# A change to a kernel

A Trainium2 kernel in raw Bass. Each change is traced through the code before it is run; then its result is given, and at the end why.

## The inputs

From the reference program:

~~~python
kernel_name = 'mk_rec_standalone_d1_rec_r8_7a23cd'
~~~

The reference program's inputs, by name, type and shape:

~~~text
r_dense_inputs: float32 [2048, 13]
r_sparse_inputs: int32 [2048, 26]
L0_rec_emb_tables: float32 [26, 12500, 64]
L0_rec_bot_W0: float32 [13, 512]
L0_rec_bot_b0: float32 [512]
L0_rec_bot_g0: float32 [512]
L0_rec_bot_beta0: float32 [512]
L0_rec_bot_W1: float32 [512, 256]
L0_rec_bot_b1: float32 [256]
L0_rec_bot_g1: float32 [256]
L0_rec_bot_beta1: float32 [256]
L0_rec_bot_W2: float32 [256, 64]
L0_rec_bot_b2: float32 [64]
L0_rec_bot_g2: float32 [64]
L0_rec_bot_beta2: float32 [64]
L0_rec_top_W0: float32 [415, 512]
L0_rec_top_b0: float32 [512]
L0_rec_top_g0: float32 [512]
L0_rec_top_beta0: float32 [512]
L0_rec_top_W1: float32 [512, 256]
L0_rec_top_b1: float32 [256]
L0_rec_top_g1: float32 [256]
L0_rec_top_beta1: float32 [256]
L0_rec_top_W2: float32 [256, 1]
L0_rec_top_b2: float32 [1]
L0_rec_top_g2: float32 [1]
L0_rec_top_beta2: float32 [1]
~~~

## The kernel

This version passes the check below. Parts that the changes do not touch are left out, as marked.

~~~python
from contextlib import ExitStack
import concourse.bass as bass
from concourse import mybir
F32 = mybir.dt.float32
F32R = mybir.dt.float32r
I32 = mybir.dt.int32
U32 = mybir.dt.uint32
ALU = mybir.AluOpType
ACT = mybir.ActivationFunctionType
P = 128
B = 2048
NF = 26
V = NF + 1
D = 64
VOCAB = 12500
DENSE = 13
H0, H1 = 512, 256
K0, K1 = H0 // P, H1 // P
EPS = 1e-5
QUAD = 32
NQ = P // QUAD
ZC = 7
UNIT = P // 2
PARTS = B // (2 * UNIT)
SLOTS = 3
LOOPS = (PARTS - 1) // SLOTS
LAST = PARTS - 1
LAST_SLOT = LAST % SLOTS
LAST_GROUPS = ((0, 8), (8, 12), (12, 13))
HALF = H0 // 2
TP = NF // 2
GROUP = 4
GROUPS = -(-TP // GROUP)
RX = UNIT // NQ
ZM = NF
CHUNK = 512
CHUNKS = B // CHUNK
CU = CHUNK // UNIT
PW = NF
FIRST_COLS = slice(0, SLOTS * PW)
LATER_COLS = slice(SLOTS * PW, PARTS * PW)
PARAMS = {}
# ... lines 43 to 47 left out
NPARAM = sum(w for _, w in PARAMS.values())
def group_pairs(g):
    return range(g * GROUP, min((g + 1) * GROUP, TP))
def quadrant_columns(q):
    return min(ZC, NF - ZC * q)
def rec_program(nc, idx, table, dense_t, params, identity, bw0, bw1, bw2, tw0x, twx, tw1, out):
    ctx = ExitStack()
    with ctx:
        def sb(name, shape, dt=F32):
            return ctx.enter_context(nc.sbuf_tensor(name, shape, dt))
        def ps(name, shape):
            return ctx.enter_context(nc.psum_tensor(name, shape, F32))
        def sem(name):
            return ctx.enter_context(nc.semaphore(name))
        idx_raw = sb("idx_raw", [P, PARTS * PW], I32)
        idx_neg = sb("idx_neg", [P, PARTS * PW])
        idx_wrapped = sb("idx_wrapped", [P, PARTS * PW])
        idx_clamped = sb("idx_clamped", [P, (PARTS + SLOTS) * PW])
        table_base = sb("table_base", [P, PW], I32)
        stage = sb("stage", [P, SLOTS, PW], U32)
        emb = sb("emb", [P, SLOTS, TP, 2, D])
        emb_last = emb[:, LAST_SLOT, :, :, :].rearrange("p k h d -> p (k h d)").rearrange(
            "p (h k d) -> p h k d", h=2, k=TP)
        TT = sb("TT", [P, 2, UNIT, V])
        Zs = sb("Zs", [P, ZC, 2 * UNIT])
        pre0 = sb("pre0", [P, 2, HALF])
        x_all = sb("x_all", [P, B])
        h0_block = sb("h0_block", [P, 2, CHUNK])
        h0_part = h0_block[:, 0, :].rearrange("p (k b) -> p k b", k=K0)
        hidden0 = {"hi": sb("hidden0_hi", [P, K0, B], F32R), "lo": sb("hidden0_lo", [P, K0, B], F32R)}
        hidden1 = sb("hidden1", [P, K1, B])
        dense_sb = hidden1[0:DENSE, 0, :]
        par = sb("par", [P, NPARAM])
        ident = sb("ident", [P, P])
        bw0_sb = sb("bw0_sb", [DENSE, H0])
        w1_sb = {"bot": sb("bw1_sb", [P, K0, H1]), "top": sb("tw1_sb", [P, K0, H1])}
        w1_scaled = {"hi": sb("w1_hi", [P, K0, H1], F32R), "lo": sb("w1_lo", [P, K0, H1], F32R)}
        bw2_sb = sb("bw2_sb", [P, K1, 2 * D])
        w2_scaled = sb("w2_scaled", [P, K1, 2 * D])
        tw0_sb = sb("tw0_sb", [P, ZC, H0])
        twx_sb = sb("twx_sb", [P, H0])
        stats = {("bot", 0): sb("stats_b0", [P, K0, CHUNKS, 6]), ("bot", 1): sb("stats_b1", [P, K1, CHUNKS, 6]),
                 ("bot", 2): sb("stats_b2", [P, 1, CHUNKS, 6]), ("top", 0): sb("stats_t0", [P, K0, PARTS, 6]),
                 ("top", 1): sb("stats_t1", [P, K1, CHUNKS, 6])}
        norm = {key: sb("norm_%s%d" % key, [P, 10, K0]) for key in
                [(n, l) for n in ("bot", "top") for l in range(3)]}
        moments = {key: sb("moments_%s%d" % key, [P, K0, 2]) for key in stats}
        bias1 = {"bot": sb("bias1_bot", [P, K1]), "top": sb("bias1_top", [P, K1])}
        bias2 = {"bot": sb("bias2_bot", [P, 1]), "top": sb("bias2_top", [P, 1])}
        shift_w1 = sb("shift_w1", [P, H1])
        shift_w2 = sb("shift_w2", [P, K1])
        tw2_rep = sb("tw2_rep", [P, K1, QUAD])
        ones = sb("ones", [P, P])
        idle_operand = sb("idle_operand", [P, CHUNK], mybir.dt.bfloat16)
        eps_col = sb("eps_col", [P, 1])
        mean_of = sb("mean_of", [P, P])
        logits = sb("logits", [P, CHUNK])
        logit_sum = sb("logit_sum", [P, 1])
        neg_mean = sb("neg_mean", [P, 1])
        logit_sq = sb("logit_sq", [P, CHUNK])
        sq_sum = sb("sq_sum", [P, 1])
        prob = sb("prob", [P, UNIT, CU])
        tr_bank = [ps("tr_bank%d" % k, [P, GROUP * P]) for k in range(2)]
        z_bank = [ps("z_bank%d" % k, [P, 512]) for k in range(2)]
        l0_bank = [ps("l0_bank%d" % k, [P, 512]) for k in range(K0)]
        last_tr_bank = [tr_bank[0], tr_bank[1], z_bank[1]]
        out_bank = [bank[:, :] for bank in l0_bank]
        small = tr_bank[1]
        first_idx_loaded = sem("first_idx_loaded")
        idx_loaded = sem("idx_loaded")
        bottom_loaded = sem("bottom_loaded")
        bw1_loaded = sem("bw1_loaded")
        ident_loaded = sem("ident_loaded")
        top_loaded = sem("top_loaded")
        base_ready = sem("base_ready")
        idx_step = sem("idx_step")
        cleared = sem("cleared")
        consts_ready = sem("consts_ready")
        slot_open = sem("slot_open")
        part_started = sem("part_started")
        landed = [[sem("landed%d_%d" % (s, g)) for g in range(GROUPS)] for s in range(SLOTS)]
# ... lines 129 to 132 left out
        z_started = sem("z_started")
        z_done = sem("z_done")
        z_taken_v = sem("z_taken_v")
        z_taken_a = sem("z_taken_a")
        l0_done = sem("l0_done")
        l0_relu = sem("l0_relu")
        top0_stats = sem("top0_stats")
        h0_hi = sem("h0_hi")
        h0_f32 = sem("h0_f32")
        h0_lo = {net: sem("h0_lo_" + net) for net in ("bot", "top")}
        w1_lo = {net: sem("w1_lo_" + net) for net in ("bot", "top")}
        shift_summed = {net: sem("shift_summed_" + net) for net in ("bot", "top")}
        last_transposed = sem("last_transposed")
        last_tt_v = sem("last_tt_v")
        last_tt_a = sem("last_tt_a")
        last_z_done = sem("last_z_done")
        last_taken_v = sem("last_taken_v")
        last_taken_a = sem("last_taken_a")
        last_l0 = sem("last_l0")
        pre0_a = sem("pre0_a")
        pre0_v = sem("pre0_v")
        last_backs = sem("last_backs")
        last_hi = sem("last_hi")
        last_lo = sem("last_lo")
        last_relu_a = sem("last_relu_a")
        last_relu_v = sem("last_relu_v")
        mm_done = {k: sem("mm_done_%s%d" % k) for k in (("bot", 0), ("bot", 1), ("bot", 2), ("top", 1))}
# ... lines 160 to 165 left out
        scaled_v = {k: sem("scaled_v_%s%d" % k) for k in (("bot", 0), ("bot", 1), ("top", 0), ("top", 1))}
        scaled_a = {k: sem("scaled_a_%s%d" % k) for k in (("bot", 0), ("top", 0))}
# ... lines 168 to 176 left out
        prob_ready = sem("prob_ready")
        stored = sem("stored")
        def p_col(net, what, layer):
            at, width = PARAMS[net, what, layer]
            return par[:, at:at + width]
        def layer_width(net, layer):
            return PARAMS[net, "b", layer][1]
        def take_z(copy, bank, h, quadrants, x0=0, x1=RX):
            for j in quadrants:
                src = bank[QUAD * j:QUAD * j + V, x0 * ZM:x1 * ZM].rearrange("p (x c) -> p x c", c=ZM)
                for q in range(NQ):
                    w = quadrant_columns(q)
                    dst = Zs[QUAD * q:QUAD * q + V, 0:w, :].rearrange(
                        "p c (h x j) -> p h x j c", h=2, j=NQ)[:, h, x0:x1, j, :]
                    last = copy(dst, src[:, :, ZC * q:ZC * q + w])
            return last
        def last_blocks(g):
            k0, k1 = LAST_GROUPS[g]
            return [(k, min(k + 2, k1)) for k in range(k0, k1, 2)]
        def last_tt(copy, h, g, f):
            nb, n0 = len(last_blocks(g)), 2 * LAST_GROUPS[g][0]
            src = last_tr_bank[g][f * D:(f + 1) * D, 0:nb * P].rearrange("p (j e b) -> p j e b", j=nb, e=2)
            if g == len(LAST_GROUPS) - 1:
                return copy(TT[0:D, h, :, n0:n0 + 2].rearrange("p b e -> p e b"), src[:, 0, :, :])
            dst = TT[0:D, h, :, n0:n0 + 4 * nb].rearrange("p b (j n) -> p j n b", n=4)
            return copy(dst[:, :, 2 * f:2 * f + 2, :], src)
        def upper_copies(n):
            return n - n // len(LAST_GROUPS)
        def last_columns(h):
            return slice(LAST * 2 * UNIT + h * UNIT, LAST * 2 * UNIT + (h + 1) * UNIT)
        def act_copy(dst, src):
            return nc.scalar.activation(dst, src, ACT.Copy)
        block = ctx.enter_context(nc.Block())
        @block.sync
        def _(sp):
            sp.dma_start(idx_raw[:, FIRST_COLS], idx[:, FIRST_COLS]).then_inc(first_idx_loaded, 16)
            sp.dma_start(idx_raw[:, LATER_COLS], idx[:, LATER_COLS]).then_inc(idx_loaded, 16)
            sp.dma_start(dense_sb[:, :], dense_t).then_inc(bottom_loaded, 16)
            sp.dma_start(bw0_sb[:, :], bw0).then_inc(bottom_loaded, 16)
            sp.dma_start(par[:, :], params).then_inc(bottom_loaded, 16)
            sp.dma_start(w1_sb["bot"][:, :, :], bw1.rearrange("(k p) n -> p k n", p=P)).then_inc(bw1_loaded, 16)
            for dup in range(2):
                sp.dma_start(bw2_sb[:, :, dup * D:(dup + 1) * D],
                             bw2.rearrange("(k p) n -> p k n", p=P)).then_inc(bw1_loaded, 16)
            sp.dma_start(ident[:, :], identity).then_inc(ident_loaded, 16)
            sp.dma_start(tw0_sb[:, :, :], tw0x).then_inc(top_loaded, 16)
            sp.dma_start(twx_sb[:, :], twx).then_inc(top_loaded, 16)
            sp.dma_start(w1_sb["top"][:, :, :], tw1.rearrange("(k p) n -> p k n", p=P)).then_inc(top_loaded, 16)
            sp.wait_ge(prob_ready, 1)
            sp.dma_start(out, prob[0:P:QUAD, :, :].rearrange("p a b -> p (a b)")).then_inc(stored, 16)
            sp.wait_ge(stored, 16)
        @block.gpsimd
        def _(pool):
            for e in range(2):
                pool.iota(table_base[e * UNIT:(e + 1) * UNIT, :], pattern=[[2 * VOCAB, TP], [0, 2]],
                          base=e * VOCAB, channel_multiplier=0).then_inc(base_ready, 1)
            with pool.Fori(0, LOOPS) as it:
                for s in range(SLOTS):
                    pool.wait_ge(slot_open, it * SLOTS + (s + 1))
                    pool.sem_inc(part_started, 1)
                    for k in range(TP):
                        for h in range(2):
                            col = 2 * k + h
                            pool.indirect_dma_start(
                                out=emb[:, s, k, h, :], out_offset=None, in_=table,
                                in_offset=bass.IndirectOffsetOnAxis(ap=stage[:, s, col:col + 1], axis=0),
                            ).then_inc(landed[s][k // GROUP], 16)
            pool.wait_ge(slot_open, PARTS)
            pool.sem_inc(part_started, 1)
            for h in range(2):
                for g, (k0, k1) in enumerate(LAST_GROUPS):
                    for k in range(k0, k1):
                        col = 2 * k + h
                        pool.indirect_dma_start(
                            out=emb_last[:, h, k, :], out_offset=None, in_=table,
                            in_offset=bass.IndirectOffsetOnAxis(ap=stage[:, LAST_SLOT, col:col + 1], axis=0),
                        ).then_inc(landed_last[h][g], 16)
            for n, o in enumerate((0, 2, 1, 3)):
                pool.wait_ge(last_hi, n + 1)
                part = slice(LAST * 2 * UNIT, B)
                pool.tensor_tensor(hidden0["lo"][:, o, part], h0_part[:, o, :], hidden0["hi"][:, o, part],
                                   ALU.subtract).then_inc(last_lo, 1)
        @block.tensor
        def _(pe):
            def keep_clock(n, bank):
                for _ in range(n):
                    nc.tensor.matmul(bank[:, :], idle_operand[:, 0:P], idle_operand[:, :], start=True, stop=True)
            def layer_out(net, layer, k):
                if k >= len(out_bank):
                    pe.wait_ge(relu_done[net, layer], k - len(out_bank) + 1)
                return out_bank[k % len(out_bank)]
            def fold_shift(net, weights, layer, width):
                pe.wait_ge(coef_ready[net, layer], 1)
                shift = norm[net, layer][:, 9, :]
                kn = layer_width(net, layer)
                for o in range(width):
                    for k in range(kn):
                        mm = nc.tensor.matmul(small[:, o:o + 1], weights[:, k, o * P:(o + 1) * P],
                                              shift[:, k:k + 1], start=(k == 0), stop=(k == kn - 1))
                mm.then_inc(fold_done[net, layer], 1)
            def layer1(net):
                order = [(0, scaled_v, 1), (2, scaled_a, 1), (1, scaled_v, 2), (3, scaled_a, 2)]
                pe.wait_ge(h0_lo[net], CHUNKS * K0 if net == "bot" else LAST * K0)
                if net == "top":
                    pe.wait_ge(last_lo, K0)
                for ch in range(CHUNKS):
                    if ch == 1:
                        pe.wait_ge(shift_summed[net], K0)
                        for o in range(K1):
                            fold = nc.tensor.matmul(small[:, o:o + 1], shift_w1[:, o * P:(o + 1) * P],
                                                    ones[:, 0:1], start=True, stop=True)
                        fold.then_inc(fold_done[net, 0], 1)
                    for o in range(K1):
                        bank = layer_out(net, 1, ch * K1 + o)
                        for n, (k, scaled, count) in enumerate(order):
                            if ch == 0 and o == 0:
                                pe.wait_ge(scaled[net, 0], count)
                            for part in ("hi", "lo"):
                                nc.tensor.matmul(bank, w1_scaled["hi"][:, k, o * P:(o + 1) * P],
                                                 hidden0[part][:, k, ch * CHUNK:(ch + 1) * CHUNK],
                                                 start=(n == 0 and part == "hi"), stop=False)
                        for n, (k, _, _) in enumerate(order):
                            if ch == 0 and o == 0:
                                pe.wait_ge(w1_lo[net], n + 1)
                            mm = nc.tensor.matmul(bank, w1_scaled["lo"][:, k, o * P:(o + 1) * P],
                                                  hidden0["hi"][:, k, ch * CHUNK:(ch + 1) * CHUNK],
                                                  start=False, stop=(n == K0 - 1))
                        mm.then_inc(mm_done[net, 1], 1)
# ... lines 305 to 310 left out
            pe.wait_ge(bw1_loaded, 48)
            pe.wait_ge(relu_done["bot", 0], CHUNKS * K0)
            layer1("bot")
            pe.wait_ge(bias_ready["bot", 0], 1)
            fold_shift("bot", bw2_sb, 1, 1)
            pe.wait_ge(scaled_v["bot", 1], 1)
            pe.wait_ge(relu_done["bot", 1], CHUNKS * K1)
            for ch in range(CHUNKS):
                bank = layer_out("bot", 2, ch)
# ... lines 320 to 363 left out
            def last_transposes(h, g):
                pe.wait_ge(landed_last[h][g], (LAST_GROUPS[g][1] - LAST_GROUPS[g][0]) * 16)
                for c, (k, k_end) in enumerate(last_blocks(g)):
                    tr = nc.tensor.transpose(last_tr_bank[g][0:(k_end - k) * D, c * P:(c + 1) * P],
                                             emb_last[:, h, k:k_end, :].rearrange("p k d -> p (k d)"),
                                             ident[:, :])
                tr.then_inc(last_transposed, 1)
            def last_z(h):
                pe.wait_ge(last_tt_v, (h + 1) * len(LAST_GROUPS))
                pe.wait_ge(last_tt_a, upper_copies((h + 1) * len(LAST_GROUPS)))
                pe.wait_ge(tt_x_written, PARTS)
                for y in range(2):
                    for x in range(y * RX // 2, (y + 1) * RX // 2):
                        for j in range(NQ):
                            one = TT[0:D, h, x * NQ + j, :]
                            mm = nc.tensor.matmul(z_bank[y][QUAD * j:QUAD * j + V, x * ZM:(x + 1) * ZM],
                                                  one, one[:, 1:V], start=True, stop=True)
                    mm.then_inc(last_z_done, 1)
            def last_layer0(h, t, columns):
                for c in columns:
                    for f in range(2):
                        acc = l0_bank[t][f * UNIT:(f + 1) * UNIT, 0:P]
                        cols = slice(f * HALF + t * P, f * HALF + (t + 1) * P)
                        if c < 0:
                            mm = nc.tensor.matmul(acc, x_all[:, last_columns(h)], twx_sb[:, cols],
                                                  start=True, stop=False)
                        else:
                            mm = nc.tensor.matmul(acc, Zs[:, c, h * UNIT:(h + 1) * UNIT],
                                                  tw0_sb[:, c, cols], start=False, stop=(c == ZC - 1))
                return mm
            def last_back(h, t, copied, relu):
                pe.wait_ge(copied, h + 1)
                if h > 0:
                    pe.wait_ge(relu, h)
                nc.tensor.transpose(l0_bank[2 + t][:, 0:P], pre0[:, h, t * P:(t + 1) * P],
                                    ident[:, :]).then_inc(last_backs, 1)
            def last_layer0_with_back(h):
                pe.wait_ge(last_taken_v, (h + 1) * 2)
                pe.wait_ge(last_taken_a, (h + 1) * 2)
                last_layer0(h, 0, range(-1, ZC)).then_inc(last_l0, 1)
                last_layer0(h, 1, range(-1, 3))
                last_back(h, 0, pre0_a, last_relu_a)
                last_layer0(h, 1, range(3, ZC)).then_inc(last_l0, 1)
# ... lines 407 to 411 left out
            keep_clock(2, tr_bank[1])
            pe.wait_ge(l0_relu, LAST * K0)
            last_layer0_with_back(0)
            last_transposes(1, 1)
            last_transposes(1, 2)
            last_back(0, 1, pre0_v, last_relu_v)
            keep_clock(1, z_bank[0])
            last_z(1)
            keep_clock(5, tr_bank[1])
            last_layer0_with_back(1)
            last_back(1, 1, pre0_v, last_relu_v)
            keep_clock(15, z_bank[0])
            layer1("top")
            keep_clock(16, z_bank[0])
            pe.wait_ge(scaled_v["top", 1], 1)
            pe.wait_ge(relu_done["top", 1], CHUNKS * K1)
            for k in range(K1):
                for j in range(CHUNKS):
                    mm = nc.tensor.matmul(out_bank[0][QUAD * j:QUAD * (j + 1), :], tw2_rep[:, k, :],
                                          hidden1[:, k, j * CHUNK:(j + 1) * CHUNK],
                                          start=(k == 0), stop=(k == K1 - 1))
                    if (k, j) == (0, CHUNKS - 1):
                        pe.wait_ge(scaled_v["top", 1], 2)
                        pe.wait_ge(bias_ready["top", 0], 1)
# ... lines 436 to 439 left out
            mm.then_inc(logits_done, 1)
            keep_clock(3, z_bank[0])
            pe.wait_ge(logit_summed, 1)
            nc.tensor.matmul(out_bank[1][:, 0:1], mean_of[:, :], logit_sum[:, :],
# ... lines 444 to 448 left out
        def _(act):
            def relu_blocks(net, layer, blocks, dest, bias):
                for n, (o, ch) in enumerate(blocks):
                    act.wait_ge(mm_done[net, layer], n + 1)
                    nc.scalar.activation(dest[:, o, ch * CHUNK:(ch + 1) * CHUNK], out_bank[n % len(out_bank)],
                                         ACT.Relu, bias=bias[:, o:o + 1]).then_inc(relu_done[net, layer], 1)
            def std(net, layer, var, ready, count):
                act.wait_ge(ready, count)
                nc.scalar.activation(norm[net, layer][:, 1, 0:layer_width(net, layer)], var, ACT.Sqrt,
                                     bias=eps_col[:, :]).then_inc(std_ready[net, layer], 1)
            def layer_std(net, layer):
                std(net, layer, moments[net, layer][:, 0:layer_width(net, layer), 1], bn_step[net, layer], 1)
            def layer1(net):
                layer_std(net, 0)
                act.wait_ge(scale_ready[net, 0], 1)
                for k in range(K0 // 2, K0):
                    nc.scalar.activation(w1_scaled["hi"][:, k, :], w1_sb[net][:, k, :], ACT.Copy,
                                         scale=norm[net, 0][:, 8, k:k + 1]).then_inc(scaled_a[net, 0], 1)
                act.wait_ge(bias_ready[net, 0], 1)
                relu_blocks(net, 1, [(o, ch) for ch in range(CHUNKS) for o in range(K1)], hidden1, bias1[net])
            act.wait_ge(bottom_loaded, 48)
            for n in range(CHUNKS * K0):
                ch, o = divmod(n, K0)
                bank, bias = out_bank[n % len(out_bank)], p_col("bot", "b", 0)[:, o:o + 1]
                act.wait_ge(mm_done["bot", 0], n + 1)
                nc.scalar.activation(hidden0["hi"][:, o, ch * CHUNK:(ch + 1) * CHUNK], bank, ACT.Relu,
                                     bias=bias).then_inc(h0_hi, 1)
                if n >= 2:
                    act.wait_ge(h0_lo["bot"], n - 1)
                nc.scalar.activation(h0_block[:, n % 2, :], bank, ACT.Relu,
                                     bias=bias).then_inc(relu_done["bot", 0], 1)
            act.wait_ge(bw1_loaded, 48)
            layer1("bot")
            layer_std("bot", 1)
            act.wait_ge(bias_ready["bot", 1], 1)
            relu_blocks("bot", 2, [(0, ch) for ch in range(CHUNKS)], x_all[:, :].rearrange("p (a b) -> p a b", a=1),
                        bias2["bot"])
            layer_std("bot", 2)
            act.wait_ge(coef_ready["bot", 2], 1)
            nc.scalar.activation(x_all[:, :], x_all[:, :], ACT.Identity, scale=norm["bot", 2][:, 8, 0:1],
                                 bias=norm["bot", 2][:, 9, 0:1]).then_inc(x_ready, 1)
            act.wait_ge(x_ready, 1)
            act.wait_ge(cleared, 1)
            with act.Fori(0, LOOPS) as it:
                for s in range(SLOTS):
                    i = it * SLOTS + s
                    for h in range(2):
                        half = slice(h * D, (h + 1) * D)
                        last = nc.scalar.activation(TT[half, 0, :, NF:V].rearrange("p b v -> p (b v)"),
                                                    x_all[half, bass.ds(i * (2 * UNIT) + h * UNIT, UNIT)],
                                                    ACT.Copy)
                    last.then_inc(tt_x_written, 1)
                    for h in range(2):
                        act.wait_ge(z_done, i * 2 + (h + 1))
                        take_z(act_copy, z_bank[h], h, (2, 3)).then_inc(z_taken_a, 1)
                    for o in range(K0):
                        act.wait_ge(l0_done, i * K0 + (o + 1))
                        nc.scalar.activation(h0_part[:, o, :], l0_bank[o][:, 0:2 * UNIT], ACT.Relu,
                                             bias=p_col("top", "b", 0)[:, o:o + 1]).then_inc(h0_f32, 1)
                        nc.scalar.activation(hidden0["hi"][:, o, bass.ds(i * (2 * UNIT), 2 * UNIT)],
                                             l0_bank[o][:, 0:2 * UNIT], ACT.Relu,
                                             bias=p_col("top", "b", 0)[:, o:o + 1]).then_inc(l0_relu, 1)
            for h in range(2):
                last = nc.scalar.activation(TT[0:D, h, :, NF:V].rearrange("p b v -> p (b v)"),
                                            x_all[0:D, last_columns(h)], ACT.Copy)
            last.then_inc(tt_x_written, 1)
            def last_upper(h, g):
                act.wait_ge(last_transposed, h * len(LAST_GROUPS) + g + 1)
                last_tt(act_copy, h, g, 1).then_inc(last_tt_a, 1)
            for h in range(2):
                for g in range(h, len(LAST_GROUPS) - 1):
                    last_upper(h, g)
                for y in range(2):
                    act.wait_ge(last_z_done, h * 2 + y + 1)
                    take_z(act_copy, z_bank[y], h, (2, 3), y * RX // 2, (y + 1) * RX // 2).then_inc(last_taken_a, 1)
                if h == 0:
                    last_upper(1, 0)
# ... lines 526 to 528 left out
                for f in range(2):
                    last = nc.scalar.activation(h0_part[:, 2 * f, h * UNIT:(h + 1) * UNIT],
                                                l0_bank[2][:, f * UNIT:(f + 1) * UNIT], ACT.Relu,
                                                bias=p_col("top", "b", 0)[:, 2 * f:2 * f + 1])
                last.then_inc(last_relu_a, 1)
            for o, relu in ((0, last_relu_a), (2, last_relu_a), (1, last_relu_v), (3, last_relu_v)):
                act.wait_ge(relu, 2)
                nc.scalar.activation(hidden0["hi"][:, o, LAST * 2 * UNIT:B], h0_part[:, o, :],
                                     ACT.Copy).then_inc(last_hi, 1)
            act.wait_ge(top_loaded, 48)
            layer1("top")
            layer_std("top", 1)
            act.wait_ge(logits_done, 1)
            act.wait_ge(bias_ready["top", 1], 1)
            nc.scalar.activation(logits[:, :], out_bank[0], ACT.Relu, bias=bias2["top"][:, :],
                                 accum_out=logit_sum[:, :]).then_inc(logit_summed, 1)
            act.wait_ge(logit_summed, 1)
            act.wait_ge(mean_ready, 1)
            nc.scalar.activation(logit_sq[:, :], logits[:, :], ACT.Square, bias=neg_mean[:, :],
                                 accum_out=sq_sum[:, :]).then_inc(sq_summed, 1)
            std("top", 2, out_bank[2][:, 0:1], sqmean_done, 1)
            act.wait_ge(coef_ready["top", 2], 1)
            nc.scalar.activation(prob[:, :, :].rearrange("p b u -> p u b"),
                                 logits[:, :].rearrange("p (u b) -> p u b", u=CU), ACT.Sigmoid,
                                 scale=norm["top", 2][:, 8, 0:1],
                                 bias=norm["top", 2][:, 9, 0:1]).then_inc(prob_ready, 1)
        @block.vector
        def _(dve):
            def chain(semaphore, count):
                done = [count]
                def step(ins):
                    done[0] += 1
                    ins.then_inc(semaphore, 1)
                    dve.wait_ge(semaphore, done[0])
                return step
            def block_stats(net, layer, blocks, src):
                for n, (o, ch) in enumerate(blocks):
                    dve.wait_ge(relu_done[net, layer], n + 1)
                    last = nc.vector.bn_stats(stats[net, layer][:, o, ch, :],
                                              src[:, o, ch * CHUNK:(ch + 1) * CHUNK])
                last.then_inc(stats_done[net, layer], 1)
                dve.wait_ge(stats_done[net, layer], 1)
            def scale_of(net, layer, step):
                v = norm[net, layer]
                w = layer_width(net, layer)
                dve.wait_ge(std_ready[net, layer], 1)
                step(nc.vector.reciprocal(v[:, 2, 0:w], v[:, 1, 0:w]))
                nc.vector.tensor_tensor(v[:, 3, 0:w], v[:, 2, 0:w], p_col(net, "g", layer), ALU.mult)
                step(nc.vector.tensor_tensor(v[:, 4, 0:w], v[:, 2, 0:w], v[:, 2, 0:w], ALU.mult))
                step(nc.vector.scalar_tensor_tensor(out=v[:, 5, 0:w], in0=v[:, 4, 0:w], scalar=-0.5,
                                                    in1=v[:, 0, 0:w], op0=ALU.mult, op1=ALU.mult))
                nc.vector.scalar_tensor_tensor(out=v[:, 8, 0:w], in0=v[:, 5, 0:w], scalar=1.5, in1=v[:, 3, 0:w],
                                               op0=ALU.add, op1=ALU.mult).then_inc(scale_ready[net, layer], 1)
                dve.wait_ge(scale_ready[net, layer], 1)
            def aggregate(net, layer, blocks):
                for k in blocks:
                    last = nc.vector.bn_aggr(moments[net, layer][:, k, :],
                                             stats[net, layer][:, k, :, :].rearrange("p a b -> p (a b)"))
                return last
            def coefficients(net, layer, scale_weights=None, blocks=None):
                v = norm[net, layer]
                w = layer_width(net, layer)
                step = chain(bn_step[net, layer], 0)
                step(aggregate(net, layer, range(w) if blocks is None else blocks))
                mean, var = moments[net, layer][:, 0:w, 0], moments[net, layer][:, 0:w, 1]
                step(nc.vector.tensor_scalar_add(v[:, 0, 0:w], var, EPS))
                scale_of(net, layer, step)
                if scale_weights:
                    scale_weights()
                step(nc.vector.tensor_tensor(v[:, 7, 0:w], v[:, 8, 0:w], mean, ALU.mult))
                nc.vector.tensor_tensor(v[:, 9, 0:w], p_col(net, "beta", layer), v[:, 7, 0:w],
                                        ALU.subtract).then_inc(coef_ready[net, layer], 1)
            def layer1(net, blocks=None):
                def scale_w1():
                    for k in range(K0 // 2):
                        nc.vector.tensor_scalar_mul(w1_scaled["hi"][:, k, :], w1_sb[net][:, k, :],
                                                    norm[net, 0][:, 8, k:k + 1]).then_inc(scaled_v[net, 0], 1)
                    for k, hi, count in ((0, scaled_v, 1), (2, scaled_a, 1), (1, scaled_v, 2), (3, scaled_a, 2)):
                        dve.wait_ge(hi[net, 0], count)
                        nc.vector.scalar_tensor_tensor(
                            out=w1_scaled["lo"][:, k, :], in0=w1_sb[net][:, k, :], scalar=norm[net, 0][:, 8, k:k + 1],
                            in1=w1_scaled["hi"][:, k, :], op0=ALU.mult, op1=ALU.subtract).then_inc(w1_lo[net], 1)
                coefficients(net, 0, scale_w1, blocks)
                dve.wait_ge(coef_ready[net, 0], 1)
                step = chain(shift_summed[net], 0)
                shift = norm[net, 0][:, 9, :]
                step(nc.vector.tensor_scalar_mul(shift_w1[:, :], w1_sb[net][:, 0, :], shift[:, 0:1]))
                for k in range(1, K0):
                    step(nc.vector.scalar_tensor_tensor(
                        out=shift_w1[:, :], in0=w1_sb[net][:, k, :], scalar=shift[:, k:k + 1],
                        in1=shift_w1[:, :], op0=ALU.mult, op1=ALU.add))
                dve.wait_ge(fold_done[net, 0], 1)
                nc.vector.tensor_tensor(bias1[net][:, :], small[:, 0:K1], p_col(net, "b", 1),
                                        ALU.add).then_inc(bias_ready[net, 0], 1)
                block_stats(net, 1, [(o, ch) for ch in range(CHUNKS) for o in range(K1)], hidden1)
            def make_rows(step, cols):
                step(nc.vector.tensor_scalar(idx_neg[:, cols], idx_raw[:, cols], 0.0, float(VOCAB),
                                             ALU.is_lt, ALU.mult))
                step(nc.vector.tensor_tensor(idx_wrapped[:, cols], idx_raw[:, cols], idx_neg[:, cols], ALU.add))
                step(nc.vector.tensor_scalar(idx_clamped[:, cols], idx_wrapped[:, cols], 0.0, float(VOCAB - 1),
                                             ALU.max, ALU.min))
            def stage_part(s, cols):
                nc.vector.tensor_tensor(stage[:, s, :], idx_clamped[:, cols], table_base[:, :],
                                        ALU.add).then_inc(slot_open, 1)
            dve.wait_ge(first_idx_loaded, 16)
            step = chain(idx_step, 0)
            make_rows(step, FIRST_COLS)
            dve.wait_ge(base_ready, 2)
            for s in range(SLOTS):
                stage_part(s, slice(s * PW, (s + 1) * PW))
            dve.wait_ge(idx_loaded, 16)
            make_rows(step, LATER_COLS)
            nc.vector.memset(Zs[:, :, :], 0.0).then_inc(cleared, 1)
            nc.vector.memset(idx_clamped[:, PARTS * PW:(PARTS + SLOTS) * PW], 0.0).then_inc(consts_ready, 1)
            nc.vector.memset(idle_operand[:, :], 0.0).then_inc(consts_ready, 1)
            nc.vector.memset(ones[:, :], 1.0).then_inc(consts_ready, 1)
            nc.vector.memset(eps_col[:, :], EPS).then_inc(consts_ready, 1)
            nc.vector.memset(mean_of[:, :], 1.0 / (QUAD * B)).then_inc(consts_ready, 1)
            dve.wait_ge(consts_ready, 5)
            dve.wait_ge(bottom_loaded, 48)
            for n in range(CHUNKS * K0):
                ch, o = divmod(n, K0)
                dve.wait_ge(relu_done["bot", 0], n + 1)
                nc.vector.bn_stats(stats["bot", 0][:, o, ch, :], h0_block[:, n % 2, :])
                dve.wait_ge(h0_hi, n + 1)
                cols = slice(ch * CHUNK, (ch + 1) * CHUNK)
                nc.vector.tensor_tensor(hidden0["lo"][:, o, cols], h0_block[:, n % 2, :],
                                        hidden0["hi"][:, o, cols], ALU.subtract).then_inc(h0_lo["bot"], 1)
            dve.wait_ge(h0_lo["bot"], CHUNKS * K0)
            dve.wait_ge(bw1_loaded, 48)
            layer1("bot")
            coefficients("bot", 1)
            for k in range(K1):
                last = nc.vector.tensor_scalar_mul(w2_scaled[:, k, :], bw2_sb[:, k, :], norm["bot", 1][:, 8, k:k + 1])
            last.then_inc(scaled_v["bot", 1], 1)
            dve.wait_ge(fold_done["bot", 1], 1)
            nc.vector.tensor_tensor(bias2["bot"][:, :], small[:, 0:1], p_col("bot", "b", 2),
                                    ALU.add).then_inc(bias_ready["bot", 1], 1)
            block_stats("bot", 2, [(0, ch) for ch in range(CHUNKS)], x_all[:, :].rearrange("p (a b) -> p a b", a=1))
            coefficients("bot", 2)
            dve.wait_ge(cleared, 1)
            with dve.Fori(0, LOOPS) as it:
                for s in range(SLOTS):
                    i = it * SLOTS + s
                    for g in range(GROUPS):
                        n0, w = 2 * group_pairs(g)[0], 2 * len(group_pairs(g))
                        dve.wait_ge(transposed, i * GROUPS + (g + 1))
                        nc.vector.tensor_copy(
                            TT[:, 0, :, n0:n0 + w].rearrange("p b n -> p n b"),
                            tr_bank[g % 2][:, 0:w * UNIT].rearrange("p (n b) -> p n b", n=w),
                        ).then_inc(tt_written, 1)
                    stage_part(s, bass.ds((i + SLOTS) * PW, PW))
                    for h in range(2):
                        dve.wait_ge(z_done, i * 2 + (h + 1))
                        take_z(nc.vector.tensor_copy, z_bank[h], h, (0, 1)).then_inc(z_taken_v, 1)
                    for o in range(K0):
                        dve.wait_ge(l0_relu, i * K0 + (o + 1))
                        nc.vector.bn_stats(stats["top", 0][:, o, bass.ds(i, 1), :].rearrange("p a b -> p (a b)"),
                                           h0_part[:, o, :]).then_inc(top0_stats, 1)
                        part = bass.ds(i * (2 * UNIT), 2 * UNIT)
                        nc.vector.tensor_tensor(hidden0["lo"][:, o, part], h0_part[:, o, :],
                                                hidden0["hi"][:, o, part], ALU.subtract).then_inc(h0_lo["top"], 1)
            def last_stats(o):
                nc.vector.bn_stats(stats["top", 0][:, o, LAST, :], h0_part[:, o, :]).then_inc(top0_stats, 1)
            def last_lower(h, g):
                dve.wait_ge(last_transposed, h * len(LAST_GROUPS) + g + 1)
                last_tt(nc.vector.tensor_copy, h, g, 0).then_inc(last_tt_v, 1)
            def last_take(h):
                for y in range(2):
                    dve.wait_ge(last_z_done, h * 2 + y + 1)
                    take_z(nc.vector.tensor_copy, z_bank[y], h, (0, 1), y * RX // 2,
                           (y + 1) * RX // 2).then_inc(last_taken_v, 1)
            def last_pre0(h):
                dve.wait_ge(last_l0, h * 2 + 2)
                nc.vector.tensor_copy(pre0[:, h, P:HALF], l0_bank[1][:, 0:P]).then_inc(pre0_v, 1)
            def last_relu(h):
                dve.wait_ge(last_backs, h * 2 + 2)
                for f in range(2):
                    o = 2 * f + 1
                    last = nc.vector.tensor_scalar(h0_part[:, o, h * UNIT:(h + 1) * UNIT],
                                                   l0_bank[3][:, f * UNIT:(f + 1) * UNIT],
                                                   p_col("top", "b", 0)[:, o:o + 1], 0.0, ALU.add, ALU.max)
                last.then_inc(last_relu_v, 1)
            for g in range(len(LAST_GROUPS)):
                last_lower(0, g)
            last_take(0)
            last_lower(1, 0)
            last_pre0(0)
            last_lower(1, 1)
            last_lower(1, 2)
            last_relu(0)
            last_take(1)
            dve.wait_ge(last_relu_a, 2)
            last_stats(0)
            last_stats(2)
            last_pre0(1)
            dve.wait_ge(top0_stats, LAST * K0 + 2)
            aggregate("top", 0, (0, 2))
            last_relu(1)
            dve.wait_ge(last_relu_v, 2)
            last_stats(1)
            last_stats(3)
            dve.wait_ge(top0_stats, PARTS * K0)
            layer1("top", (1, 3))
            def scale_w2():
                for k in range(K1):
                    last = nc.vector.tensor_scalar(tw2_rep[:, k, :], ones[:, 0:QUAD],
                                                   p_col("top", "W", 2)[:, k:k + 1],
                                                   norm["top", 1][:, 8, k:k + 1], ALU.mult, ALU.mult)
                last.then_inc(scaled_v["top", 1], 1)
            coefficients("top", 1, scale_w2)
            dve.wait_ge(coef_ready["top", 1], 1)
            nc.vector.tensor_tensor(shift_w2[:, :], norm["top", 1][:, 9, 0:K1], p_col("top", "W", 2),
                                    ALU.mult).then_inc(scaled_v["top", 1], 1)
            dve.wait_ge(fold_done["top", 1], 1)
            nc.vector.tensor_tensor(bias2["top"][:, :], small[:, 8:9], p_col("top", "b", 2),
                                    ALU.add).then_inc(bias_ready["top", 1], 1)
# ... lines 746 to 750 left out
            nc.vector.tensor_scalar_add(v[:, 0, 0:1], out_bank[2][:, 0:1], EPS).then_inc(bn_step["top", 2], 1)
            scale_of("top", 2, chain(bn_step["top", 2], 1))
            nc.vector.tensor_scalar(v[:, 9, 0:1], neg_mean[:, :], v[:, 8, 0:1], p_col("top", "beta", 2),
                                    ALU.mult, ALU.add).then_inc(coef_ready["top", 2], 1)
def kernel(**inputs):
    import numpy as np
    import concourse.bacc as bacc
    from concourse import mybir as mb
    from concourse.bass_utils import run_bass_kernel_spmd as run
    def get(name):
        return np.ascontiguousarray(inputs[name])
    def columns(vec):
        return vec.reshape(-1, P).T
    dense_t = get("r_dense_inputs").reshape(CHUNKS, UNIT, CU, DENSE).transpose(3, 0, 2, 1).reshape(DENSE, B)
    idx = get("r_sparse_inputs").reshape(CHUNKS, UNIT, CU // 2, 2, TP, 2)
    idx = idx.transpose(5, 1, 0, 2, 4, 3).reshape(P, PARTS * PW)
    params = np.zeros((P, NPARAM), np.float32)
    for (net, what, layer), (at, width) in PARAMS.items():
        vec = get("L0_rec_%s_%s%d" % (net, what, layer)).reshape(-1)
        if vec.size < P:
            vec = np.tile(vec, P // vec.size)
        params[:, at:at + width] = columns(vec)
    w0 = get("L0_rec_top_W0")
    twx = np.zeros((P, H0), np.float32)
    twx[0:D] = w0[0:D]
    tw0x = np.zeros((P, ZC, H0), np.float32)
    for row, (n, m) in enumerate(zip(*np.triu_indices(V, k=1))):
        q, c = divmod(m - 1, ZC)
        tw0x[QUAD * q + n, c] = w0[D + row]
    arrays = {
        "idx": np.ascontiguousarray(idx),
        "table": get("L0_rec_emb_tables").reshape(NF * VOCAB, D),
        "dense_t": np.ascontiguousarray(dense_t),
        "params": params,
        "identity": np.eye(P, dtype=np.float32),
        "bw0": get("L0_rec_bot_W0"), "bw1": get("L0_rec_bot_W1"), "bw2": get("L0_rec_bot_W2"),
        "tw0x": tw0x, "twx": twx, "tw1": get("L0_rec_top_W1"),
    }
    nc = bacc.Bacc("TRN2", target_bir_lowering=False, num_devices=1)
    args = [nc.dram_tensor(k, a.shape, mb.dt.from_np(a.dtype), kind="ExternalInput").ap() for k, a in arrays.items()]
    out = nc.dram_tensor("out", (CHUNKS, CHUNK), mb.dt.float32, kind="ExternalOutput").ap()
    rec_program(nc, *args, out)
    result = run(nc, [arrays], core_ids=[0])
    return result.results[0]["out"].reshape(B, 1)
~~~

## The check

Each version is built for the chip and then run in the instruction-level simulator with its race detector on. The run must end, and the outputs must be finite and agree with the reference within bounds. A version can fail by a data race, a semaphore race, a deadlock, NaN or inf, wrong values, a read of memory that it has not written, or a refusal by the build. The simulator fills memory that was never written with NaN and refuses most reads of bytes that still belong to an earlier tile. The race detector takes semaphore waits and drains, with what follows from them, as order. Queue order serves between TensorE's matmuls and transposes, except in the row-tile case below; on another engine it does not order a compute instruction's write after an earlier compute instruction's read, whatever the distance. It also counts as data races, when nothing orders them, two engines on one PSUM bank and 32-partition quadrant, reads included; two matmuls from different row tiles of one tiling mode into one bank and quadrant; and two Pool instructions in which different Q7 cores both read or both write the same 16 partitions, the cores being counted from each operand's start partition. A wait on an engine's compute instruction covers its earlier compute instructions. Most reads of SBUF or PSUM bytes last written under another tensor's name are refused, padding included.

## Change 1, to the kernel above

~~~diff
--- before.py
+++ after.py
@@ -106,6 +106,8 @@
         neg_mean = sb("neg_mean", [P, 1])
         logit_sq = sb("logit_sq", [P, CHUNK])
         sq_sum = sb("sq_sum", [P, 1])
+        extra = sb("extra", [P, 8 * D])
+        xl = sem("xl")
         prob = sb("prob", [P, UNIT, CU])
         tr_bank = [ps("tr_bank%d" % k, [P, GROUP * P]) for k in range(2)]
         z_bank = [ps("z_bank%d" % k, [P, 512]) for k in range(2)]
@@ -222,6 +224,12 @@
             sp.dma_start(tw0_sb[:, :, :], tw0x).then_inc(top_loaded, 16)
             sp.dma_start(twx_sb[:, :], twx).then_inc(top_loaded, 16)
             sp.dma_start(w1_sb["top"][:, :, :], tw1.rearrange("(k p) n -> p k n", p=P)).then_inc(top_loaded, 16)
+            sp.wait_ge(slot_open, 1)
+            with sp.Fori(0, 2) as t:
+                for r in range(8):
+                    row = sp.value_load(stage[r:r + 1, 0, bass.ds(t, 1)], min_val=0, max_val=NF * VOCAB - 1)
+                    sp.dma_start(extra[r:r + 1, bass.ds(t * D, D)], table[bass.ds(row, 1), :]).then_inc(xl, 16)
+            sp.wait_ge(xl, 16 * 16)
             sp.wait_ge(prob_ready, 1)
             sp.dma_start(out, prob[0:P:QUAD, :, :].rearrange("p a b -> p (a b)")).then_inc(stored, 16)
             sp.wait_ge(stored, 16)
~~~

### Trace

1. The hunks in order.
- Hunk 1 adds SBUF tensor `extra` [128, 512] F32, 2048 bytes per partition, and semaphore `xl`.
- Hunk 2 extends the SP stream after the last `top_loaded` load. It adds a wait `slot_open >= 1`, then a two-trip `Fori` with eight `value_load`s per trip from `stage[r:r + 1, 0, t]`. Each load feeds a DMA of one `table` row into `extra`, adding 16 to `xl`. A wait `xl >= 256` follows, ahead of the old `prob_ready` wait.

2. Space. The large tensors per partition are `hidden0` 65536, `emb` 19968, `hidden1` 16384, `tw0_sb` 14336, `TT` 13824, `x_all` 8192, `w1_sb` 8192 and `w1_scaled` 8192. With the smaller tensors the total is about 191.6 thousand bytes, and with `extra` about 193.7 thousand. The Trainium skill's SBUF page gives about 208 KiB usable (212992 bytes). Roughly 19 thousand bytes remain, so the build does not run out here.

3. Destination indices. At t=0 the DMAs write `extra[r, 0:64]` for r=0..7, and at t=1 `extra[r, 64:128]`. There are sixteen disjoint runs, all inside 512 columns. Nothing reads `extra`, so its unwritten columns never matter, and no two DMAs overlap.

4. Source indices. `stage` is U32 and holds `idx_clamped + table_base`. For partition r<64 and columns 0 and 1, the `iota` gives base 0 with pattern step 0 inside the pair. The values therefore lie in 0..12499, within `max_val` 324999. Could a later refill yield a bad row? Those are clamped to 0..VOCAB-1 too, or are zero in the padded columns. The access stays in bounds whichever value is read.

5. First write before first read. DVE runs `stage_part(0, ...)` with `.then_inc(slot_open, 1)`, so `slot_open` = 1 means that slot 0 is complete. DVE is the only incrementer, and its increments are in order. SP's `wait_ge(slot_open, 1)` orders the initial write before every `value_load`. No uninitialised bytes are read, and no other increment can be first to meet this wait.

6. `xl`. Two trips of eight DMAs at 16 each make 256, and the only wait is for 16*16 = 256. That is the full total, so partial completions of different DMAs cannot stand in for each other. Does the wait hang? The DMAs need only `slot_open` 1, which DVE reaches after `first_idx_loaded` and `base_ready`. Both come from loads and Pool work independent of the new SP code. The output store is merely delayed until both `xl` and `prob_ready` are met, and no cycle appears.

7. Next writer of slot 0. In DVE's `Fori`, trip it=0, s=0, i=0, `stage_part(s, bass.ds((i + SLOTS) * PW, PW))` writes `stage[:, 0, :]` from columns 78..103. This covers partitions 0..7 and columns 0 and 1, exactly the bytes that SP loads. The question is what makes this write follow SP's sixteen reads.

8. DVE's waits on the way there are `idx_loaded`, `bottom_loaded`, `bw1_loaded`, `relu_done`, `cleared`, and `transposed` up to i*GROUPS+4 = 4. The SP-derived ones (`idx_loaded`, `bottom_loaded`, `bw1_loaded`) belong to DMAs issued before the new block. `transposed` is paired with PE work on gathered embeddings. It protects Pool's gathers from `stage`, whose completions go to `landed[0][*]`, and it says nothing of SP. `ident_loaded` and `top_loaded` also precede the block. The only signals from the new block are `xl`, waited on by SP alone, and later `stored`, also SP alone.

9. The left-out lines of PE and the other blocks cannot close this. They predate the change and cannot name `xl`, and no earlier SP increment follows a `value_load`. So there is a read on SP and a write on DVE of the same bytes with no path between them. The same holds at the middle trip it=2, i=6 and at the last trip it=4, i=12, where slot 0 is rewritten again.

10. Is it harmless in time? DVE does the whole bottom network first, so SP will usually have loaded its registers by then, and the values would go to the unused `extra` anyway. Elapsed time is not order for the detector, which between SP and DVE accepts only semaphores, drains and what follows from them. The remaining doubt is whether the register load is recorded as an SBUF read.

11. Neighbours on SP. The earlier DMAs touch other tensors. The final `out` DMA reads `prob` behind `prob_ready`. `table` is only read. The single-row DMAs are plain F32 copies with a register offset in DRAM, with no cast or accumulation.

12. Weighing. Space, bounds, first write and the `xl` count close. The one open place is `value_load` of `stage[r:r + 1, 0, ...]` against DVE's refill of slot 0, unordered on every schedule. The forecast is a data race, with a pass left possible only if the detector does not track the register load.

Verdict before the run: it fails with a data race (chance of passing: 14 in 100).

### Result

The version failed with a data race.

~~~text
RaceCondition: Single-core race (core 0)
WRITE(stage) without proper synchronization with prior op READ(stage) which is SP_sequencer instruction #22, but this WRITE is only synchronized with SP_sequencer instructions through #18.
Prior Instruction I-75 :  SP TensorLoad out=[R[SP_tmp_load_stage_70]] in=[dt.uint32@stage_set:R[SP_tmp_73][[78, 1], [1, 1]], dt.uint32@stage_set:R[SP_tpb_base_hi][[78, 1], [1, 1]]] 
Current Instruction I-2526 : DVE TensorTensor out=[dt.uint32@stage_set:[[78, 128], [1, 26]]] in=[dt.float32@idx_clamped_set:R[DVE_tmp_2533][[494, 128], [1, 26]], dt.int32@table_base_set:[[26, 128], [1, 26]]] op=AluOpType.add  update:S[slot_open]++1
~~~

## Trying a fix

Steps 7 to 9 found it: SP's `TensorLoad` I-75, instruction #22, against DVE's refill I-2526, synchronized only through #18. DVE needs a wait covering all sixteen loads; `xl` at 256 supplies it, once, ahead of its `Fori`. Slots 1 and 2 have no SP reader.

~~~diff
--- before.py
+++ after.py
@@ -676,4 +676,5 @@
             coefficients("bot", 2)
             dve.wait_ge(cleared, 1)
+            dve.wait_ge(xl, 16 * 16)
             with dve.Fori(0, LOOPS) as it:
                 for s in range(SLOTS):
~~~

Each DMA is issued by SP after its own `value_load`, so the full count of 256 puts all sixteen reads before every refill of slot 0. SP needs only `slot_open` 1 for these DMAs, which DVE gives long before the new wait, so no cycle arises. No increment of `xl` is left uncounted, and no space is added. The remaining risk is a second fault behind the first, such as the dynamic writes to `extra`. Chance of passing: 90 in 100.

The patched version passed the check.

The pass confirms the wait: the refill of slot 0 now follows every SP load; it was not run on a chip. It cures the fault but orders more than needed. At the loop head, DVE's four `TT` copies of part 0, which come before the first refill, also wait, and for landed data where finished loads would do, so that overlap with SP's DMAs is given up. Directly ahead of `stage_part` in the loop, the same wait would leave those copies free.

## Why change 1 failed

The deciding rule is the check's: a write needs a path of semaphore waits or drains after another engine's earlier read of the same bytes, however far apart they run. Before the change only Pool read the slot, covered likely by gather completions that PE awaits before `transposed`; those PE lines are left out.

On a chip the accesses would be unordered too, but by the code either value is a valid row and `extra` is never read. The output would not change, so in effect only the checker objects (not run).

The trace in hindsight. The forecast was right, by the right cause; steps 7 and 9 decided it, and the pass of the patched version bears them out.

Step 8 is false in its list, "DVE's waits on the way there are `idx_loaded`, `bottom_loaded`, `bw1_loaded`, `relu_done`, `cleared`, and `transposed`". DVE also awaits `consts_ready`, `h0_hi`, `std_ready`, `scaled_a`, `fold_done` and `stats_done`, among others. None carries the new SP reads. Step 4's "or are zero in the padded columns" does not arise for slot 0: its last refill, at i = 12, takes columns 390 to 415, and the padding begins at 416.

Step 9 rested partly on left-out lines, inferring that they cannot name `xl`; the message bears the conclusion out. The doubt in steps 10 and 12, whether a register load counts as an SBUF read, is settled: the load is logged as a read of `stage`.

To carry over. When an added read, here a `value_load`, takes bytes that another engine writes again later, check the path from that read to the next write as well as the wait for the first fill. A completion semaphore awaited only by the reader's own engine gives no such path unless that engine then signals the writer.
